# A change to a kernel

A Trainium2 kernel in raw Bass. Each change is traced through the code before it is run; then its result is given, and at the end why.

## The inputs

From the reference program:

~~~python
kernel_name = 'mk_adj_resnorm_d2_adj_r2_7d6f2f'
~~~

The reference program's inputs, by name, type and shape:

~~~text
x: float32 [2048, 512]
adj: float32 [2048, 2048]
L0_gnn_W_seq: float32 [512, 512]
L0_gnn_a1: float32 [32]
L0_gnn_a2: float32 [32]
L0_gnn_W_out: float32 [512, 512]
L0_gnn_b_out: float32 [512]
L1_gnn_W: float32 [8, 512, 64]
L1_gnn_a1: float32 [8, 64]
L1_gnn_a2: float32 [8, 64]
L1_gnn_W1: float32 [256, 512]
L1_gnn_b1: float32 [256]
L1_gnn_W2: float32 [128, 256]
L1_gnn_b2: float32 [128]
L1_gnn_W3: float32 [256, 128]
L1_gnn_b3: float32 [256]
L1_gnn_W4: float32 [512, 256]
L1_gnn_b4: float32 [512]
~~~

## The kernel

This version passes the check below. Parts that the changes do not touch are left out, as marked.

~~~python
from contextlib import ExitStack
import concourse.bass as bass
from concourse import mybir
ds = bass.ds
P = 128
N = 2048
D = 512
T = N // P
KT = D // P
PARTS = 3
UNITS = 16
FREED0 = 8
AHEAD = 4
PAIR = 2
NORM_AT = (6, 8, 10, 12)
THR_AT, HIGH_AT, MIDDLE_AT, BUILD_AT = 0, 10, 13, (4, 10, 14)
X1_LAG = 7
BANKS = 8
FIRST_PARTS = (slice(0, T // 2), slice(T // 2, T - 2), slice(T - 2, T))
FIRST_SHARES = len(FIRST_PARTS)
ADJ_SLOTS = 4
ADJ_TILE = 8
MASKS0 = 2 * T
BIG = 2.0 ** 80
SIGNS = 0x80808080
MINUS_TWO = 192.0
LIFT = 64.0
EPS = 1e-5
GROUPS = (0, 4, 8, 12, 16)
GROUPS2 = (0, 4, 8, 12, 14, 16)
class Layer:
    def __init__(self, name, heads, body_units, vector_tiles, whole_tiles, second_slots, early, masked):
        self.name = name
        self.H = heads
        self.DH = D // heads
        self.C = self.DH + 1
        self.W = heads * N // UNITS
        self.NI = self.W // P
        self.per_bank = self.NI // BANKS
        self.UH = UNITS // heads
        self.PT = T // self.UH
        self.GROUP = PARTS * self.C + PARTS * self.C % 2
        self.TILE = 2 * self.GROUP
        self.SB = body_units
        self.Q = UNITS // body_units
        self.vector_tiles, self.shared_tile = vector_tiles
        self.whole_tiles = whole_tiles
        self.EARLY, self.MASKED = early, masked
        self.scalar_tiles = [t for t in range(T) if t not in self.vector_tiles or t == self.shared_tile]
        self.split_tiles = [t for t in range(T) if t not in whole_tiles]
        self.SECOND, self.OWN_SECOND = second_slots
    def head(self, q, s):
        return self.SB // self.UH * q + s // self.UH
    def pack_slot(self, s):
        return s // self.UH % 2
    def share(self, s):
        return slice(self.half(s) * self.PT, (self.half(s) + 1) * self.PT)
    def half(self, s):
        return s % self.UH
L0 = Layer("l0", 16, 4, ((5, 9, 13), 9), (0, 1), (8, 4), 10, 12)
L1 = Layer("l1", 8, 4, ((), None), (), (8, 8), 4, 4)
LAYERS = (L0, L1)
def gat_kernel(nc, xT, x, adjT, w_seq, a1_0, a2_0, w_out, b_out, w_heads, a1_1, a2_1,
               w1T, b1, w2T, b2, w3T, b3, w4T, b4, out, rows, x1_keep):
    dt = mybir.dt
    ALU = mybir.AluOpType
    ACT = mybir.ActivationFunctionType
    X = mybir.AxisListType.X
    f32, bf16, f8, u32, u8 = dt.float32, dt.bfloat16, dt.float8e4, dt.uint32, dt.uint8
    RMAX = bass.bass_isa.ReduceOp.max
    ctx = ExitStack()
    with ctx:
        def sb(name, shape, dtype):
            return ctx.enter_context(nc.sbuf_tensor(name, shape, dtype))
        def sem(name):
            return ctx.enter_context(nc.semaphore(name))
        near8 = sb("near8", [P, T, N], f8)
        feat = sb("feat", [P, T, D], f32)
        featT = feat[:, :, :].rearrange("p t (k n) -> p t k n", k=KT)
        vals = sb("vals", [P, T, D], f32)
        w_proj = sb("w_proj", [P, 2, KT, D], f32)
        net_w = w_proj[:, :, :, :].rearrange("p i k n -> p (i k n)")
        w1_sb = net_w[:, 0:1024].rearrange("p (k n) -> p k n", k=KT)
        w4_sb = net_w[:, 1024:2048].rearrange("p (k n) -> p k n", k=2)
        w2_sb = net_w[:, 2048:2304].rearrange("p (k n) -> p k n", k=2)
        w3_sb = net_w[:, 2304:2560]
        b4_sb = net_w[:, 2560:3072]
        b1_sb = sb("b1_sb", [P, 2], f32)
# ... lines 89 to 94 left out
        BB = sb("BB", [P, T * 16 * 2], f32)
# ... lines 96 to 109 left out
        SECOND_AT = {lay.name: T * lay.W for lay in LAYERS}
        ROW_AT = {lay.name: (T + lay.OWN_SECOND) * lay.W for lay in LAYERS}
        PACK_AT = {lay.name: ROW_AT[lay.name] + 2 * 4 * lay.W for lay in LAYERS}
        ROW0, PACK0 = ROW_AT["l0"], PACK_AT["l0"]
        PROD1 = PACK_AT["l1"] + 2 * 2 * T * L1.TILE
        ARENA = max(PACK_AT["l0"] + 2 * 4 * T * L0.TILE, PROD1 + 4 * L1.PT * 2 * L1.C)
        arena = sb("arena", [P, ARENA // 4], f32)
# ... lines 117 to 121 left out
        TMP = T * D
# ... lines 123 to 129 left out
        psum = ctx.enter_context(nc.psum_tensor("psum", [P, BANKS, 512], f32))
# ... lines 131 to 135 left out
        net_in = sem("net_in")
        adj_in_done = [sem(f"adj_in_done_{i}") for i in range(ADJ_SLOTS)]
        adj_made = sem("adj_made")
        ident_step = sem("ident_step")
        dve_order = sem("dve_order")
# ... lines 141 to 144 left out
        S = {}
        for lay in LAYERS:
            for what in ("wa_made", "scores_ready", "scores_copied", "ab_ready", "bmax_part_made",
                         "bmax_made", "exps_ready", "exps_made", "a_rows_out",
                         "v_ready", "v_copied", "x_made", "hi_made", "r_made", "mid_made", "lo_made",
                         "row_loaded0", "row_loaded1", "thr_made", "step_made",
                         "compare_made", "first_made", "second_made", "mask_slots_free", "acc_ready", "acc_free",
                         "norm_order", "hid_made", "pad_made"):
                S[lay.name, what] = sem(f"{lay.name}_{what}")
# ... lines 154 to 183 left out
        def bb(lay):
            return BB[:, 0:T * lay.H * 2].rearrange("p (t h m) -> p t h m", t=T, m=2)
        def wv(lay):
            return ww[:, 0:T * lay.H * 2].rearrange("p (h t m) -> p h t m", t=T, m=2)
        def thrv(lay):
            return thr[:, 0:T * lay.H * 2].rearrange("p (h m t) -> p h m t", t=T, m=2)
        def abv(lay):
            return ab[:, 0:T * 2 * lay.H].rearrange("p (t c) -> p t c", t=T)
        def adj_slot(s):
            o = (2 * N, 3 * N, ROW0 // 4 + N, PACK0 // 4 + T * L0.TILE)[s]
            return flat[:, o:o + N]
        def width(tiles):
            return tiles.stop - tiles.start
        def firsts(lay, t, tiles=1):
            return flat.bitcast(f8)[:, t * lay.W:(t + tiles) * lay.W]
        def seconds(lay, s, t, tiles=1):
            use = (len(lay.split_tiles) * s + lay.split_tiles.index(t)) % lay.SECOND
            if use >= lay.OWN_SECOND:
                o = (use - lay.OWN_SECOND) * lay.W
                return w_proj[:, 1, :, :].rearrange("p k n -> p (k n)").bitcast(f8)[:, o:o + tiles * lay.W]
            o = SECOND_AT[lay.name] + use * lay.W
            return flat.bitcast(f8)[:, o:o + tiles * lay.W]
        def row(lay, slot):
            o = ROW_AT[lay.name] // 4 + slot * lay.W
            return flat[:, o:o + lay.W]
        prod = flat[:, PROD1 // 4:PROD1 // 4 + L1.PT * 2 * L1.C]\
            .rearrange("p (t m c) -> p t m c", t=L1.PT, m=2)
        def grouped(x):
            return x.rearrange("p (t m g) -> p t m g", t=T, m=2)
        def words(slot):
            o = PACK_AT["l0"] // 4 + slot * T * L0.TILE
            return flat[:, o:o + T * L0.TILE]
        def pack(lay, slot):
            if lay is L0:
                return grouped(words(slot).bitcast(bf16)[:, 1::2])
            o = PACK_AT["l1"] // 2 + slot * T * L1.TILE
            return grouped(flat.bitcast(bf16)[:, o:o + T * L1.TILE])
        def in_parts(lay, x):
            return x[:, :, :, 0:PARTS * lay.C].rearrange("p t m (r c) -> p t m r c", r=PARTS)
        def parts(lay, slot):
            return in_parts(lay, pack(lay, slot))
        def bank_out(lay, it, m0, m1):
            c = lay.GROUP
            o = (it % lay.per_bank) * 2 * c
            return psum[:, it // lay.per_bank, o + m0 * c:o + m1 * c]
        def near(lay, s, t):
            return near8[:, t, lay.half(s) * lay.W:(lay.half(s) + 1) * lay.W]
        def near_pair(lay, s, t):
            return near8[:, t:t + PAIR, lay.half(s) * lay.W:(lay.half(s) + 1) * lay.W]
        def v_bank(lay, t):
            return ((4, 5, 6) if lay is L0 else (6, 0, 1))[t % 3]
        BLOCK = 3
        FREED = T - BLOCK
        def slot_free(engine, gate, lay, q, s, t):
            n = lay.name
            if isinstance(q, int) and q == 0 and s == 0:
                return
            if t >= FREED:
                engine.wait_ge(S[n, "acc_ready"], BANKS * lay.SB * q + BANKS * s)
            else:
                engine.wait_ge(S[n, "mask_slots_free"],
                               FREED * lay.SB * q + (FREED * (s - 1) + max(BLOCK, t + 1) + FREED0))
            engine.sem_inc(gate, 1)
        block = ctx.enter_context(nc.Block())
        @block.sync
        def _(sp):
            def store_rows(lay):
                sp.wait_ge(S[lay.name, "scores_copied"], 1)
                for c in range(4):
                    sp.dma_start(rows[0:lay.H, c * 512:(c + 1) * 512], scT[32 * c:32 * c + lay.H, :])\
                        .then_inc(S[lay.name, "a_rows_out"], 16)
            def load_row(lay, q, s):
                units = rows[0:lay.H, :].rearrange("h (g n) -> (h g) n", g=lay.UH)
                sp.dma_start(row(lay, s), units[ds(2 * q + s, 1), :].partition_broadcast(P))\
                    .then_inc(S[lay.name, f"row_loaded{s}"], 16)
            def later_rows(lay):
                with sp.Fori(1, UNITS // 2, 1) as q:
                    for s in range(2):
                        sp.wait_ge(S[lay.name, "first_made"], 2 * T * q + (T * s - T + MASKS0))
                        load_row(lay, q, s)
            sp.dma_start(w_proj[:, 0, :, :], w_seq.rearrange("(k p) n -> p k n", p=P)).then_inc(w_in[0], 16)
            for c in range(4):
                tiles = slice(max(4 * c, 1), 4 * c + 4)
                sp.dma_start(featT[:, tiles, :, :].rearrange("p t k n -> p (t k n)"),
                             xT[:, c, D if c == 0 else 0:]).then_inc(x_in[c], 16)
            for t in range(T):
                if t >= ADJ_SLOTS:
                    sp.wait_ge(adj_made, t - ADJ_SLOTS + 1)
                sp.dma_start(adj_slot(t % ADJ_SLOTS), adjT[t * P:(t + 1) * P, :])\
                    .then_inc(adj_in_done[t % ADJ_SLOTS], 16)
            sp.wait_ge(adj_made, T)
            load_row(L0, 0, 1)
            for dst, src in ((b1_sb[:, :], b1), (b2_sb[:, :], b2), (b3_sb[:, :], b3)):
                sp.dma_start(dst, src).then_inc(const_in, 16)
            sp.wait_ge(S["l0", "v_ready"], T)
            sp.dma_start(w_proj[:, 0, :, :], w_out.rearrange("(k p) n -> p k n", p=P)).then_inc(w_in[2], 16)
            later_rows(L0)
            sp.wait_ge(S["l0", "thr_made"], UNITS)
            sp.dma_start(b_out_sb, b_out.partition_broadcast(P)).then_inc(const_in, 16)
            sp.wait_ge(S["l0", "acc_ready"], BANKS * UNITS)
            sp.dma_start(w_proj[:, 1, :, :], w_heads.rearrange("(k p) n -> p k n", p=P))\
                .then_inc(w_in[1], 16)
# ... lines 286 to 299 left out
            sp.wait_ge(x1_turned, T)
            sp.wait_ge(S["l1", "a_rows_out"], 64)
            for s in range(2):
                load_row(L1, 0, s)
            sp.wait_ge(S["l1", "v_ready"], T)
            for dst, src in ((w1_sb, w1T.rearrange("(k p) n -> p k n", p=P)),
                             (w2_sb, w2T.rearrange("(k p) n -> p k n", p=P)),
# ... lines 307 to 310 left out
            later_rows(L1)
            sp.wait_ge(S["l1", "acc_ready"], BANKS * UNITS)
            for t in range(T):
                if t >= 2:
# ... lines 315 to 324 left out
        def _(pool):
            nc.gpsimd.memset(ident[:, :], 0.0).then_inc(ident_step, 1)
            pool.wait_ge(ident_step, 1)
            nc.gpsimd.affine_select(out=ident[:, :], in_=ident[:, :], compare_op=ALU.not_equal, fill=1.0,
                                    base=0, pattern=[[-1, P]], channel_multiplier=1)\
                .then_inc(ident_step, 1)
            for lay in LAYERS:
                pool.wait_ge(S[lay.name, "bmax_part_made"], 1)
                nc.gpsimd.partition_all_reduce(bmax[:, 0:lay.H], bmax_part[:, 0:lay.H], P, RMAX)\
                    .then_inc(S[lay.name, "bmax_made"], 1)
        @block.scalar
        def _(act):
            first = featT[:, 0:4, :, :].rearrange("p t k n -> p (t k n)")
            act.dma_start(first[:, 0:D], xT[:, 0, 0:D]).then_inc(x_first, 16)
            for v, src in enumerate((a1_0, a2_0)):
                act.dma_start(a_bcs[0][:, v, :], src.partition_broadcast(P)).then_inc(a_in[0], 16)
            def exps(lay):
                n = lay.name
                act.wait_ge(S[n, "exps_ready"], 2)
                nc.scalar.activation(BB[:, 0:T * lay.H * 2], BB[:, 0:T * lay.H * 2], ACT.Exp)\
                    .then_inc(S[n, "exps_made"], 1)
                nc.scalar.activation(ww[:, 0:T * lay.H * 2], ww[:, 0:T * lay.H * 2], ACT.Exp)\
                    .then_inc(S[n, "exps_made"], 1)
            def copy_v(lay, t):
                act.wait_ge(S[lay.name, "v_ready"], t + 1)
                nc.scalar.activation(vals[:, t, :], psum[:, v_bank(lay, t), :], ACT.Copy)\
                    .then_inc(S[lay.name, "v_copied"], 1)
            def high(slot, tiles, n_made):
                act.wait_ge(S["l1", "x_made"], n_made)
                nc.scalar.activation(parts(L1, slot)[:, tiles, :, 0, :], prod[:, 0:width(tiles)],
                                     ACT.Copy).then_inc(S["l1", "hi_made"], 1)
            def middle(slot, tiles, n_made):
                act.wait_ge(S["l1", "r_made"], n_made)
                nc.scalar.activation(parts(L1, slot)[:, tiles, :, 1, :], prod[:, 0:width(tiles)],
                                     ACT.Copy).then_inc(S["l1", "mid_made"], 1)
            def compares(lay, v_left, early_share):
                n = lay.name
                mine = lay.scalar_tiles
                def compare(q, s, c):
                    t = mine[c]
                    slot_free(act, act_gate, lay, q, s, t)
                    part = slice(0, 3 * N // 4) if t == lay.shared_tile else slice(0, lay.W)
                    nc.scalar.activation(firsts(lay, t).bitcast(u8)[:, part],
                                         row(lay, s % 2)[:, part], ACT.Identity,
                                         bias=thr_unit[:, s % 2, 0, t:t + 1], scale=BIG)\
                        .then_inc(S[n, "step_made"], 1)
                def unit_in(q, s):
                    act.wait_ge(S[n, f"row_loaded{s % 2}"], 16 * (lay.SB // 2) * q + 16 * (s // 2 + 1))
                    act.wait_ge(S[n, "thr_made"], lay.SB * q + (s + 1))
                def unit(q, s, done=0):
                    if not done:
                        unit_in(q, s)
                    share = (lay.pack_slot(s + lay.UH), lay.share(s), lay.SB * q + (s + 1 + FIRST_SHARES))
                    build = lay is L1 and not (isinstance(q, int) and q == lay.Q - 1 and s >= lay.SB - lay.UH)
                    for c in range(done, len(mine)):
                        compare(q, s, c)
                        if build and mine[c] == HIGH_AT:
                            if lay.half(s) == 0 and not (isinstance(q, int) and q == 0 and s == 0):
                                act.wait_ge(S[n, "acc_ready"], BANKS * lay.SB * q + BANKS * s)
                            high(*share)
                        if build and mine[c] == MIDDLE_AT:
                            middle(*share)
                def first_parts(i):
                    if lay is L1:
                        high(0, FIRST_PARTS[i], i + 1)
                        middle(0, FIRST_PARTS[i], i + 1)
                done = 0
                for t in v_left:
                    here = early_share.get(t, 0)
                    if here and not done:
                        first_parts(0)
                        unit_in(0, 0)
                    for c in range(done, done + here):
                        if lay is L0 and mine[c] >= ADJ_TILE:
                            act.wait_ge(adj_made, T - ADJ_SLOTS + 1 + (mine[c] - ADJ_TILE) // 4)
                        compare(0, 0, c)
                    done += here
# ... lines 402 to 412 left out
            for t in range(4):
                copy_v(L0, t)
            act.wait_ge(S["l0", "scores_copied"], 1)
            for c in range(4):
                act.dma_start(rows[0:L0.H, c * 512:(c + 1) * 512], scT[32 * c:32 * c + L0.H, :])\
                    .then_inc(S["l0", "a_rows_out"], 16)
            copy_v(L0, 4)
            act.wait_ge(S["l0", "a_rows_out"], 64)
            act.dma_start(row(L0, 0), rows[0:1, :].partition_broadcast(P)).then_inc(S["l0", "row_loaded0"], 16)
            copy_v(L0, 5)
            exps(L0)
# ... lines 424 to 447 left out
            exps(L1)
            act.wait_ge(S["l1", "a_rows_out"], 64)
            act.wait_ge(x1_out, 16 * T)
            compares(L1, range(11, T), {12: 2, 13: 1, 14: 1})
            def enc_exp(t):
                act.wait_ge(min_made, t + 1)
                nc.scalar.activation(yb[:, t % 2, :], yb[:, t % 2, :], ACT.Exp).then_inc(exp_made, 1)
            def enc_copy(t):
                act.wait_ge(e_turned, t + 1)
                nc.scalar.activation(encT[:, t // 4 % 2, :, t % 4 * P:(t % 4 + 1) * P],
                                     psum[:, t % 2, :].rearrange("p (k n) -> p k n", k=KT),
                                     ACT.Copy).then_inc(e_copied, 1)
            def relu(c, i, dst, bank, bias):
                act.wait_ge(h_ready, 5 * c + i + 1)
                nc.scalar.activation(dst, psum[:, bank, :], ACT.Relu, bias=bias).then_inc(h_made, 1)
# ... lines 463 to 492 left out
        def _(dve):
            ordered = [0]
            def link(ins):
                ordered[0] += 1
                ins.then_inc(dve_order, 1)
                dve.wait_ge(dve_order, ordered[0])
            def scores_of_weights(lay, i):
                wprod, a_bc = wprods[i], a_bcs[i]
                dve.wait_ge(w_in[i], 16)
                dve.wait_ge(a_in[i], 32)
                length = lay.DH if lay is L0 else D
                groups = KT * D // length
                for v in range(2):
# ... lines 506 to 512 left out
                    if v == 0:
                        link(last)
                    else:
                        last.then_inc(S[lay.name, "wa_made"], 1)
            def copy_scores(lay):
                n = lay.name
                dve.wait_ge(S[n, "scores_ready"], 1)
                nc.vector.tensor_copy(scT, psum[:, 7, :]).then_inc(S[n, "scores_copied"], 1)
            def factors(lay):
# ... lines 522 to 529 left out
                thr_t = thrv(lay).rearrange("p h m t -> p m t h")
                nc.vector.tensor_scalar(thr_t[:, 0], b_v, BIG, None, ALU.mult)
                link(nc.vector.tensor_scalar(thr_t[:, 1], b_v, -1.0, None, ALU.mult))
                dve.wait_ge(S[n, "bmax_made"], 1)
                tv = tmp[:, 0:T * H].rearrange("p (t h) -> p t h", t=T)
# ... lines 535 to 543 left out
                nc.vector.tensor_scalar(w_t[:, 1], tw, -0.8, 0.0, ALU.mult, ALU.min)\
                    .then_inc(S[n, "exps_ready"], 1)
            def convert_adj(t):
                s = t % ADJ_SLOTS
                dve.wait_ge(adj_in_done[s], 16 * (t // ADJ_SLOTS + 1))
                nc.vector.tensor_scalar(near8[:, t, :].bitcast(u8), adj_slot(s), 0.0, MINUS_TWO,
                                        ALU.is_gt, ALU.mult).then_inc(adj_made, 1)
            def enc_min(t):
                if t >= 2:
                    dve.wait_ge(enc_made, t - 1)
                nc.vector.tensor_scalar(yb[:, t % 2, :], feat[:, t, :], 0.0, None, ALU.min)\
                    .then_inc(min_made, 1)
            def enc_end(t):
                dve.wait_ge(exp_made, t + 1)
                nc.vector.scalar_tensor_tensor(out=feat[:, t, :], in0=yb[:, t % 2, :], scalar=-1.0,
                                               in1=feat[:, t, :], op0=ALU.add, op1=ALU.max)\
                    .then_inc(enc_made, 1)
            def enc(c):
                for t in range(4 * c, 4 * c + 4):
                    enc_min(t)
                    if t > 4 * c:
                        enc_end(t - 1)
                enc_end(4 * c + 3)
            def attention(lay, part):
                n = lay.name
                mine, theirs = lay.vector_tiles, lay.scalar_tiles
                SB, UH = lay.SB, lay.UH
                def thresholds(q, s):
                    nc.vector.tensor_copy(
                        thr_unit[:, s % 2, :, :],
                        thrv(lay)[:, ds(lay.head(q, s), 1), :, :].rearrange("p o m t -> p (o m) t"))\
                        .then_inc(S[n, "thr_made"], 1)
                def build(head, slot, tiles, made, step):
                    read = parts(lay, slot)[:, tiles]
                    if lay is L0:
                        own = in_parts(L0, grouped(words(slot)))[:, tiles]
                        x, r, low = own[:, :, :, 0, :], own[:, :, :, 1, :], own[:, :, :, 2, :]
                    else:
                        x = r = prod[:, 0:width(tiles)]
                        low = read[:, :, :, 2, :]
                    if step == 0:
                        if lay is L1 and not (isinstance(made, int) and made == 1):
                            dve.wait_ge(S[n, "lo_made"], made - 1)
                        b_h = bb(lay)[:, tiles, ds(head, 1), :].rearrange("p t o m -> p t (o m)")
                        v_h = vals[:, tiles, ds(head * lay.DH, lay.DH)]
                        nc.vector.tensor_tensor(
                            x[:, :, :, 0:lay.DH],
                            v_h.unsqueeze(2).broadcast_to([P, width(tiles), 2, lay.DH]),
                            b_h.unsqueeze(3).broadcast_to([P, width(tiles), 2, lay.DH]), ALU.mult)
                        nc.vector.tensor_copy(x[:, :, :, lay.DH], b_h).then_inc(S[n, "x_made"], 1)
                    elif step == 1:
                        dve.wait_ge(S[n, "x_made" if lay is L0 else "hi_made"], made)
                        nc.vector.tensor_tensor(r, x, read[:, :, :, 0, :], ALU.subtract)\
                            .then_inc(S[n, "r_made"], 1)
                    else:
                        dve.wait_ge(S[n, "r_made" if lay is L0 else "mid_made"], made)
                        nc.vector.tensor_tensor(low, r, read[:, :, :, 1, :], ALU.subtract)\
                            .then_inc(S[n, "lo_made"], 1)
                def compare(q, s, t):
                    slot_free(dve, dve_gate, lay, q, s, t)
                    part = slice(3 * N // 4 if t == lay.shared_tile else 0, N)
                    nc.vector.tensor_scalar(firsts(lay, t).bitcast(u8)[:, part], row(lay, s % 2)[:, part],
                                            thr_unit[:, s % 2, 1, t:t + 1],
                                            255.0, ALU.is_ge, ALU.mult)\
                        .then_inc(S[n, "compare_made"], 1)
                def masks(q, s, t):
                    for u in range(t, t + PAIR):
                        if u in mine:
                            c = mine.index(u)
                            dve.wait_ge(S[n, "compare_made"], SB * len(mine) * q + (len(mine) * s + c + 1))
                    last = [u for u in range(t, t + PAIR) if u in theirs]
                    if last:
                        c = theirs.index(last[-1])
                        dve.wait_ge(S[n, "step_made"], SB * len(theirs) * q + (len(theirs) * s + c + 1))
                    tiles = firsts(lay, t, PAIR).bitcast(u32).rearrange("p (t n) -> p t n", t=PAIR)
                    nc.vector.scalar_tensor_tensor(
                        out=tiles, in0=tiles, scalar=SIGNS, in1=near_pair(lay, s, t).bitcast(u32),
                        op0=ALU.bitwise_xor, op1=ALU.bitwise_and).then_inc(S[n, "first_made"], PAIR)
                def seconds_of(q, s, t):
                    if t in lay.whole_tiles:
                        return
                    split = lay.split_tiles
                    last = t + PAIR - 1
                    back = split.index(last) - lay.SECOND
                    if back >= 0:
                        slot_free(dve, dve_gate, lay, q, s + 1, split[back])
                    else:
                        slot_free(dve, dve_gate, lay, q, s, split[back + len(split)])
                    dve.wait_ge(S[n, "first_made"], T * SB * q + (T * s + last + 1 + MASKS0))
                    dve.sem_inc(dve_gate, 1)
                    nc.vector.tensor_scalar(seconds(lay, s, t, PAIR).bitcast(u32),
                                            firsts(lay, t, PAIR).bitcast(u32),
                                            SIGNS, 1, ALU.bitwise_and, ALU.logical_shift_right)\
                        .then_inc(S[n, "second_made"], PAIR)
                c = lay.GROUP
                per = lay.per_bank * 2
                def drain_banks(q, s, b):
                    dve.wait_ge(S[n, "acc_ready"], SB * BANKS * q + (BANKS * s + b + 2))
                    nc.vector.tensor_reduce(
                        num[:, b * per * lay.C:(b + 2) * per * lay.C]
                        .rearrange("p (b g c) -> p b g c", b=2, c=lay.C),
                        psum[:, b:b + 2, 0:per * c].rearrange("p b (g k) -> p b g k", g=per)
                        [:, :, :, 0:PARTS * lay.C].rearrange("p b g (r c) -> p b g c r", r=PARTS),
                        X, ALU.add).then_inc(S[n, "acc_free"], 2)
                def normalise(q, s, step, its=None, extra=0):
                    its = its or slice(0, lay.NI)
                    count = width(its)
                    size = lay.NI * lay.C
                    nv = num[:, 0:2 * size].rearrange("p (t m c) -> p t m c", t=lay.NI, m=2)[:, its]
                    dn = den[:, 0:size].rearrange("p (t c) -> p t c", t=lay.NI)[:, its]
                    rc = rec[:, its]
                    tiles = slice(lay.half(s) * lay.NI + its.start, lay.half(s) * lay.NI + its.stop)
                    if step == 0:
                        dve.wait_ge(S[n, "acc_free"],
                                    SB * BANKS * q + (BANKS * s + its.stop // lay.per_bank + BANKS))
                        w = wv(lay)[:, ds(lay.head(q, s), 1), tiles, :].rearrange("p o t m -> p (o t) m")
                        nc.vector.tensor_tensor(nv, nv, w.unsqueeze(3).broadcast_to([P, count, 2, lay.C]),
                                                ALU.mult).then_inc(S[n, "norm_order"], 1)
                        return
                    dve.wait_ge(S[n, "norm_order"], 3 * SB * q + (3 * s + step + extra))
                    if step == 1:
                        nc.vector.tensor_tensor(dn, nv[:, :, 0, :], nv[:, :, 1, :], ALU.add)\
                            .then_inc(S[n, "norm_order"], 1)
                    elif step == 2:
                        nc.vector.reciprocal(rc, dn[:, :, lay.DH]).then_inc(S[n, "norm_order"], 1)
                    else:
                        nc.vector.tensor_tensor(
                            feat[:, tiles, ds(lay.head(q, s) * lay.DH, lay.DH)],
                            dn[:, :, 0:lay.DH], rc.unsqueeze(2).broadcast_to([P, count, lay.DH]),
                            ALU.mult).then_inc(S[n, "hid_made"], 1)
                def unit(q, s, last=False):
                    first = isinstance(q, int) and q == 0 and s == 0
                    before = (q, s - 1) if s else (q - 1, SB - 1)
                    dve.wait_ge(S[n, f"row_loaded{s % 2}"], 16 * (SB // 2) * q + 16 * (s // 2 + 1))
                    share = s + UH
                    for t in range(lay.EARLY if first else 0, T, PAIR):
                        if t == AHEAD and not first:
                            for b in range(0, BANKS, 2):
                                drain_banks(*before, b)
                        if not first or t >= lay.MASKED:
                            masks(q, s, t)
                        if not first and t in NORM_AT:
                            normalise(*before, NORM_AT.index(t))
                        if t == THR_AT and not (last and s == SB - 1):
                            thresholds(*((q, s + 1) if s + 1 < SB else (q + 1, 0)))
                        if t in BUILD_AT and not (last and share >= SB):
                            build(lay.head(q, share), lay.pack_slot(share), lay.share(s),
                                  SB * q + (s + 1 + FIRST_SHARES), BUILD_AT.index(t))
                        for u in range(t + PAIR, t + 2 * PAIR):
                            if u in mine:
                                compare(q, s, u)
                        seconds_of(q, s, t)
                def clear_pad(slot):
                    whole = grouped(words(slot)) if lay is L0 else pack(L1, slot)
                    nc.vector.memset(whole[:, :, :, PARTS * lay.C:], 0.0)\
                        .then_inc(S[n, "pad_made"], 1)
                def start():
                    dve.sem_inc(S[n, "first_made"], MASKS0)
                    dve.sem_inc(S[n, "acc_free"], BANKS)
                    thresholds(0, 0)
                def first_part(i):
                    if i == 0:
                        dve.wait_ge(S[n, "exps_made"], 2)
                        dve.wait_ge(S[n, "a_rows_out"], 64)
                        clear_pad(0)
                        if lay.whole_tiles:
                            turned = bb(lay)[:, 0:len(lay.whole_tiles), :, 1]
                            link(nc.vector.tensor_scalar(turned, turned, -1.0, None, ALU.mult))
                    dve.wait_ge(S[n, "v_copied"], FIRST_PARTS[i].stop)
                    for step in range(3):
                        build(0, 0, FIRST_PARTS[i], i + 1, step)
                def early_masks(t):
                    if t == 0:
                        dve.wait_ge(S[n, "thr_made"], 1)
                        dve.wait_ge(S[n, "row_loaded0"], 16)
                    for u in range(t + PAIR, t + 2 * PAIR):
                        if u in mine:
                            compare(0, 0, u)
                    masks(0, 0, t)
                    seconds_of(0, 0, t)
                if part == "start":
                    start()
                    return
                if lay is L0:
                    convert_adj(8)
                    early_masks(0)
                    convert_adj(9)
                    first_part(0)
                    convert_adj(10)
                    early_masks(2)
                    convert_adj(11)
                    convert_adj(12)
                    early_masks(4)
                    convert_adj(13)
                    early_masks(6)
                    convert_adj(14)
                    convert_adj(15)
                    dve.wait_ge(adj_made, T)
                    clear_pad(1)
                    early_masks(8)
                    masks(0, 0, 10)
                    first_part(1)
                    first_part(2)
                    thresholds(0, 1)
                    build(1, 1, lay.share(1), 1 + FIRST_SHARES, 0)
                else:
                    first_part(0)
                    clear_pad(1)
                    for t in range(0, lay.EARLY, PAIR):
                        early_masks(t)
                    first_part(1)
                    first_part(2)
                    thresholds(0, 1)
                for s in range(SB):
                    unit(0, s)
                with dve.Fori(1, lay.Q - 1, 1) as q:
                    for s in range(SB):
                        unit(q, s)
                for s in range(SB):
                    unit(lay.Q - 1, s, True)
                if lay is L1:
                    dve.wait_ge(S[n, "hid_made"], UNITS - 1)
                    enc(0)
                end = (lay.Q - 1, SB - 1)
                for i in range(2):
                    for b in range(i * BANKS // 2, (i + 1) * BANKS // 2, 2):
                        drain_banks(*end, b)
                    for step in range(4):
                        normalise(*end, step, slice(i * lay.NI // 2, (i + 1) * lay.NI // 2), 3 * i)
            nc.vector.memset(wa[:, 1, :, 2 * L1.H:], 0.0).then_inc(wa_cleared, 1)
            scores_of_weights(L0, 0)
            def convert(first, end):
                for t in range(first, end):
                    convert_adj(t)
            convert(0, 3)
            copy_scores(L0)
            convert(3, 4)
            factors(L0)
# ... lines 782 to 785 left out
            def y_of(t):
                dve.wait_ge(o_ready, t + 1)
                nc.vector.tensor_tensor(yb[:, t % 2, :], psum[:, 2 + t % 2, :], b_out_sb, ALU.add)\
                    .then_inc(y_made, 1)
                dve.wait_ge(y_made, t + 1)
                nc.vector.tensor_scalar(eb[:, t % 2, :], yb[:, t % 2, :], 0.0, None, ALU.min)\
                    .then_inc(m_made, 1)
            def stat(t):
                link(nc.vector.bn_stats(stats[:, t % 2, :], resid[:, t, :]))
                return nc.vector.bn_aggr(mv[:, t, :], stats[:, t % 2, :])
            def z_of(t):
                s = t % 2
                dve.wait_ge(e_made, t + 1)
                nc.vector.scalar_tensor_tensor(out=eb[:, s, :], in0=eb[:, s, :], scalar=-1.0, in1=yb[:, s, :],
                                               op0=ALU.add, op1=ALU.max).then_inc(z_order, 1)
                dve.wait_ge(z_order, t + 1)
                dve.wait_ge(resid_in[s], 16 * (t // 2 + 1))
                link(nc.vector.tensor_tensor(resid[:, t, :], eb[:, s, :], resid[:, t, :], ALU.add))
                link(stat(t))
            def variances(g, made, groups=GROUPS):
                tiles = slice(*groups[g:g + 2])
                nc.vector.tensor_scalar(std[:, tiles], mv[:, tiles, 1], EPS, None, ALU.add)\
                    .then_inc(made, 1)
            def normed(g, back, made, groups=GROUPS):
                tiles = slice(*groups[g:g + 2])
                dve.wait_ge(back, g + 1)
                link(nc.vector.reciprocal(rstd[:, tiles], std[:, tiles]))
                for t in range(tiles.start, tiles.stop):
                    nc.vector.tensor_scalar(resid[:, t, :], resid[:, t, :], mv[:, t, 0:1], rstd[:, t:t + 1],
                                            ALU.subtract, ALU.mult).then_inc(made, 1)
            for t in range(T + 1):
                if t < T:
                    y_of(t)
                if t >= 1:
                    z_of(t - 1)
                if t >= 4 and t % 4 == 0:
                    variances(t // 4 - 1, var_made)
                if t >= 6 and t % 4 == 2:
                    normed((t - 6) // 4, std_made, x1_made)
            normed(3, std_made, x1_made)
# ... lines 826 to 832 left out
            def bias_residual(t):
                dve.wait_ge(x1_back[t % 2], 16 * (t // 2 + 1))
                nc.vector.tensor_tensor(resid[:, t, :], resid[:, t, :], b4_sb, ALU.add)\
                    .then_inc(res_biased, 1)
            def final(t):
                s = t % 2
                dve.wait_ge(f_ready, t + 1)
                dve.wait_ge(res_biased, t + 1)
                nc.vector.tensor_tensor(resid[:, t, :], psum[:, 7 if s else 6, :], resid[:, t, :], ALU.add)\
                    .then_inc(f_read, 1)
                dve.wait_ge(f_read, t + 1)
                link(stat(t))
            dve.wait_ge(net_in, 80)
            for c in range(4):
                if c == 1:
                    dve.wait_ge(S["l1", "hid_made"], UNITS + 1)
                if c < 3:
                    enc(c + 1)
# ... lines 851 to 868 left out
        def _(pe):
            def scores_of(lay):
                i = LAYERS.index(lay)
                for k in range(KT):
                    for c in range(4):
                        last = nc.tensor.matmul(
                            psum[32 * c:32 * c + 32, 7, :].rearrange("p (t n) -> p t n", t=4),
                            wa[:, i, k, :], featT[:, 4 * c:4 * c + 4, k, :],
                            start=(k == 0), stop=(k == KT - 1))
                last.then_inc(S[lay.name, "scores_ready"], 1)
            def turn_scores(lay):
                pe.wait_ge(S[lay.name, "scores_copied"], 1)
                for u in range(4):
                    last = nc.tensor.transpose(psum[:, 3, u * P:(u + 1) * P],
                                               scT[:, u * P:(u + 1) * P], ident[:, :])
                last.then_inc(S[lay.name, "ab_ready"], 1)
            def v_of(lay, t):
                i = LAYERS.index(lay)
                if t >= 3:
                    pe.wait_ge(S[lay.name, "v_copied"], t - 2)
                for k in range(KT):
                    last = nc.tensor.matmul(psum[:, v_bank(lay, t), :], featT[:, t, k, :],
                                            w_proj[:, i, k, :], start=(k == 0), stop=(k == KT - 1))
                last.then_inc(S[lay.name, "v_ready"], 1)
            def attention(lay):
                n = lay.name
                SB = lay.SB
# ... lines 896 to 900 left out
                def masks_wait(q, s, t):
                    if t in lay.whole_tiles:
                        pe.wait_ge(S[n, "first_made"], T * SB * q + (T * s + t + 1 + MASKS0))
                    else:
                        split = lay.split_tiles
                        pe.wait_ge(S[n, "second_made"],
                                   len(split) * SB * q + (len(split) * s + split.index(t) + 1))
                    pe.sem_inc(pe_gate, 1)
                def products(s, t, it):
                    at = slice(it * P, (it + 1) * P)
                    first = t == 0 and it % lay.per_bank == 0
                    src = pack(lay, lay.pack_slot(s))[:, t]
                    if t in lay.whole_tiles:
                        nc.tensor.matmul(bank_out(lay, it, 0, 2),
                                         firsts(lay, t)[:, at],
                                         src.rearrange("p m c -> p (m c)"),
                                         start=first, stop=(t == T - 1), skip_group_check=True)
                        return nc.tensor.matmul(bank_out(lay, it, 1, 2), near(lay, s, t)[:, at],
                                                src[:, 1, :], start=False, stop=(t == T - 1),
                                                skip_group_check=True)
                    tiles = (firsts(lay, t), seconds(lay, s, t))
                    for i, m in enumerate((0, 1) if it % 2 == 0 else (1, 0)):
                        last = nc.tensor.matmul(bank_out(lay, it, m, m + 1), tiles[m][:, at], src[:, m, :],
# ... lines 924 to 926 left out
                for q in range(lay.Q):
                    for s in range(SB):
# ... lines 929 to 949 left out
                        if first:
                            pe.wait_ge(S[n, "lo_made"], FIRST_SHARES)
                        masks_wait(q, s, T - 1)
                        for b in range(BANKS):
# ... lines 954 to 957 left out
            def turn(t, bank, src):
                for k in range(KT):
                    last = nc.tensor.transpose(psum[:, bank, k * P:(k + 1) * P],
                                               src[:, t, k * P:(k + 1) * P], ident[:, :])
                return last
# ... lines 963 to 968 left out
            v_of(L0, 3)
            pe.wait_ge(S["l0", "wa_made"], 1)
            for c in range(1, 4):
                pe.wait_ge(x_in[c], 16)
# ... lines 973 to 978 left out
            attention(L0)
            pe.wait_ge(S["l0", "acc_free"], BANKS * UNITS + 4)
            pe.wait_ge(w_in[2], 16)
            for t in range(-1, T + X1_LAG):
                if 0 <= t + 1 < T:
                    if t + 1 in (0, T // 2):
                        pe.wait_ge(S["l0", "hid_made"], UNITS + (t + 1) // (T // 2))
                    if t >= 1:
                        pe.wait_ge(h_copied, t)
# ... lines 988 to 1000 left out
                if 0 <= t - X1_LAG < T:
                    pe.wait_ge(x1_made, t - X1_LAG + 1)
                    if t == X1_LAG:
                        pe.wait_ge(S["l0", "acc_free"], BANKS * UNITS + BANKS)
                    if t >= X1_LAG + 2:
                        pe.wait_ge(x1_copied, t - X1_LAG - 1)
# ... lines 1007 to 1011 left out
            pe.wait_ge(wa_cleared, 1)
            pe.wait_ge(S["l1", "wa_made"], 1)
            scores_of(L1)
            v_of(L1, 8)
# ... lines 1016 to 1019 left out
            attention(L1)
            pe.wait_ge(S["l1", "acc_free"], BANKS * UNITS + 2)
            def turn_enc(t):
                pe.wait_ge(enc_made, t + 1)
                if t >= 2:
                    pe.wait_ge(e_copied, t - 1)
                turn(t, t % 2, feat).then_inc(e_turned, 1)
            def out_of(t):
                pe.wait_ge(h_made, 5 * (t // 4) + 5)
                if t >= 2:
                    pe.wait_ge(f_read, t - 1)
                for k in range(2):
                    last = nc.tensor.matmul(psum[:, 7 if t % 2 else 6, :],
                                            h3T[:, k, t % 4 * P:(t % 4 + 1) * P], w4_sb[:, k, :],
                                            start=(k == 0), stop=(k == 1))
                last.then_inc(f_ready, 1)
            def others(c, *steps):
                for what, i in steps:
                    if what is out_of and c >= 1:
                        out_of(4 * c - 4 + i)
                    if what is turn_enc and c < 3:
                        turn_enc(4 * c + 4 + i)
            for t in range(4):
                turn_enc(t)
            pe.wait_ge(S["l1", "acc_free"], BANKS * UNITS + BANKS)
            pe.wait_ge(net_in, 80)
            for c in range(4):
# ... lines 1047 to 1067 left out
def kernel(x, adj, L0_gnn_W_seq, L0_gnn_a1, L0_gnn_a2, L0_gnn_W_out, L0_gnn_b_out, L1_gnn_W, L1_gnn_a1,
# ... lines 1069 to 1073 left out
    def flat(a, *shape):
        return np.ascontiguousarray(np.asarray(a)).reshape(*shape)
    def turned(a):
        return np.ascontiguousarray(np.asarray(a).T)
    def columns(a, n):
        return np.ascontiguousarray(np.asarray(a).reshape(n, 128).T)
# ... lines 1080 to 1093 left out
    args = [nc.dram_tensor(n, a.shape, mb.dt.from_np(a.dtype), kind="ExternalInput").ap()
            for n, a in arrays.items()]
    out = nc.dram_tensor("out", (T, P, D), mb.dt.float32, kind="ExternalOutput").ap()
    rows = nc.dram_tensor("rows", (16, N), mb.dt.float32).ap()
    x1_keep = nc.dram_tensor("x1_keep", (T, P, D), mb.dt.float32).ap()
# ... lines 1099 to 1102 left out
~~~

## The check

Each version is built for the chip and then run in the instruction-level simulator with its race detector on. The run must end, and the outputs must be finite and agree with the reference within bounds. A version can fail by a data race, a semaphore race, a deadlock, NaN or inf, wrong values, a read of memory that it has not written, or a refusal by the build. The simulator fills memory that was never written with NaN and refuses most reads of bytes that still belong to an earlier tile.

## Change 1, to the kernel above

~~~diff
--- before.py
+++ after.py
@@ -29,7 +29,7 @@
 GROUPS = (0, 4, 8, 12, 16)
 GROUPS2 = (0, 4, 8, 12, 14, 16)
 class Layer:
-    def __init__(self, name, heads, body_units, vector_tiles, whole_tiles, second_slots, early, masked):
+    def __init__(self, name, heads, body_units, vector_tiles, whole_tiles, second_slots, early, masked, join):
         self.name = name
         self.H = heads
         self.DH = D // heads
@@ -45,7 +45,7 @@
         self.Q = UNITS // body_units
         self.vector_tiles, self.shared_tile = vector_tiles
         self.whole_tiles = whole_tiles
-        self.EARLY, self.MASKED = early, masked
+        self.EARLY, self.MASKED, self.JOIN = early, masked, join
         self.scalar_tiles = [t for t in range(T) if t not in self.vector_tiles or t == self.shared_tile]
         self.split_tiles = [t for t in range(T) if t not in whole_tiles]
         self.SECOND, self.OWN_SECOND = second_slots
@@ -57,8 +57,8 @@
         return slice(self.half(s) * self.PT, (self.half(s) + 1) * self.PT)
     def half(self, s):
         return s % self.UH
-L0 = Layer("l0", 16, 4, ((5, 9, 13), 9), (0, 1), (8, 4), 10, 12)
-L1 = Layer("l1", 8, 4, ((), None), (), (8, 8), 4, 4)
+L0 = Layer("l0", 16, 4, ((5, 9, 13), 9), (0, 1), (8, 4), 8, 12, 4)
+L1 = Layer("l1", 8, 4, ((), None), (), (8, 8), 4, 4, 2)
 LAYERS = (L0, L1)
 def gat_kernel(nc, xT, x, adjT, w_seq, a1_0, a2_0, w_out, b_out, w_heads, a1_1, a2_1,
                w1T, b1, w2T, b2, w3T, b3, w4T, b4, out, rows, x1_keep):
@@ -228,8 +228,8 @@
             return psum[:, it // lay.per_bank, o + m0 * c:o + m1 * c]
         def near(lay, s, t):
             return near8[:, t, lay.half(s) * lay.W:(lay.half(s) + 1) * lay.W]
-        def near_pair(lay, s, t):
-            return near8[:, t:t + PAIR, lay.half(s) * lay.W:(lay.half(s) + 1) * lay.W]
+        def near_tiles(lay, s, t):
+            return near8[:, t:t + lay.JOIN, lay.half(s) * lay.W:(lay.half(s) + 1) * lay.W]
         def v_bank(lay, t):
             return ((4, 5, 6) if lay is L0 else (6, 0, 1))[t % 3]
         BLOCK = 3
@@ -607,18 +607,18 @@
                                             255.0, ALU.is_ge, ALU.mult)\
                         .then_inc(S[n, "compare_made"], 1)
                 def masks(q, s, t):
-                    for u in range(t, t + PAIR):
+                    for u in range(t, t + lay.JOIN):
                         if u in mine:
                             c = mine.index(u)
                             dve.wait_ge(S[n, "compare_made"], SB * len(mine) * q + (len(mine) * s + c + 1))
-                    last = [u for u in range(t, t + PAIR) if u in theirs]
+                    last = [u for u in range(t, t + lay.JOIN) if u in theirs]
                     if last:
                         c = theirs.index(last[-1])
                         dve.wait_ge(S[n, "step_made"], SB * len(theirs) * q + (len(theirs) * s + c + 1))
-                    tiles = firsts(lay, t, PAIR).bitcast(u32).rearrange("p (t n) -> p t n", t=PAIR)
+                    tiles = firsts(lay, t, lay.JOIN).bitcast(u32).rearrange("p (t n) -> p t n", t=lay.JOIN)
                     nc.vector.scalar_tensor_tensor(
-                        out=tiles, in0=tiles, scalar=SIGNS, in1=near_pair(lay, s, t).bitcast(u32),
-                        op0=ALU.bitwise_xor, op1=ALU.bitwise_and).then_inc(S[n, "first_made"], PAIR)
+                        out=tiles, in0=tiles, scalar=SIGNS, in1=near_tiles(lay, s, t).bitcast(u32),
+                        op0=ALU.bitwise_xor, op1=ALU.bitwise_and).then_inc(S[n, "first_made"], lay.JOIN)
                 def seconds_of(q, s, t):
                     if t in lay.whole_tiles:
                         return
@@ -676,23 +676,24 @@
                     before = (q, s - 1) if s else (q - 1, SB - 1)
                     dve.wait_ge(S[n, f"row_loaded{s % 2}"], 16 * (SB // 2) * q + 16 * (s // 2 + 1))
                     share = s + UH
-                    for t in range(lay.EARLY if first else 0, T, PAIR):
+                    for t in range(lay.EARLY if first else 0, T, lay.JOIN):
                         if t == AHEAD and not first:
                             for b in range(0, BANKS, 2):
                                 drain_banks(*before, b)
                         if not first or t >= lay.MASKED:
                             masks(q, s, t)
-                        if not first and t in NORM_AT:
-                            normalise(*before, NORM_AT.index(t))
                         if t == THR_AT and not (last and s == SB - 1):
                             thresholds(*((q, s + 1) if s + 1 < SB else (q + 1, 0)))
-                        if t in BUILD_AT and not (last and share >= SB):
-                            build(lay.head(q, share), lay.pack_slot(share), lay.share(s),
-                                  SB * q + (s + 1 + FIRST_SHARES), BUILD_AT.index(t))
-                        for u in range(t + PAIR, t + 2 * PAIR):
+                        for u in range(t + lay.JOIN, t + 2 * lay.JOIN):
                             if u in mine:
                                 compare(q, s, u)
-                        seconds_of(q, s, t)
+                        for p in range(t, t + lay.JOIN, PAIR):
+                            if not first and p in NORM_AT:
+                                normalise(*before, NORM_AT.index(p))
+                            if p in BUILD_AT and not (last and share >= SB):
+                                build(lay.head(q, share), lay.pack_slot(share), lay.share(s),
+                                      SB * q + (s + 1 + FIRST_SHARES), BUILD_AT.index(p))
+                            seconds_of(q, s, p)
                 def clear_pad(slot):
                     whole = grouped(words(slot)) if lay is L0 else pack(L1, slot)
                     nc.vector.memset(whole[:, :, :, PARTS * lay.C:], 0.0)\
@@ -716,32 +717,32 @@
                     if t == 0:
                         dve.wait_ge(S[n, "thr_made"], 1)
                         dve.wait_ge(S[n, "row_loaded0"], 16)
-                    for u in range(t + PAIR, t + 2 * PAIR):
+                    for u in range(t + lay.JOIN, t + 2 * lay.JOIN):
                         if u in mine:
                             compare(0, 0, u)
                     masks(0, 0, t)
-                    seconds_of(0, 0, t)
                 if part == "start":
                     start()
                     return
                 if lay is L0:
                     convert_adj(8)
-                    early_masks(0)
                     convert_adj(9)
                     first_part(0)
                     convert_adj(10)
-                    early_masks(2)
+                    early_masks(0)
                     convert_adj(11)
+                    seconds_of(0, 0, 2)
                     convert_adj(12)
+                    convert_adj(13)
+                    dve.wait_ge(adj_made, T - ADJ_SLOTS + 1)
                     early_masks(4)
-                    convert_adj(13)
-                    early_masks(6)
+                    seconds_of(0, 0, 4)
                     convert_adj(14)
                     convert_adj(15)
+                    seconds_of(0, 0, 6)
                     dve.wait_ge(adj_made, T)
                     clear_pad(1)
-                    early_masks(8)
-                    masks(0, 0, 10)
+                    masks(0, 0, 8)
                     first_part(1)
                     first_part(2)
                     thresholds(0, 1)
@@ -751,6 +752,7 @@
                     clear_pad(1)
                     for t in range(0, lay.EARLY, PAIR):
                         early_masks(t)
+                        seconds_of(0, 0, t)
                     first_part(1)
                     first_part(2)
                     thresholds(0, 1)
~~~

### Trace

1. Hunks in diff order.
 - `Layer` gains `join`. L0 becomes EARLY 8 (was 10), MASKED 12, JOIN 4. L1 keeps 4, 4 and gets JOIN 2.
 - `near_pair` becomes `near_tiles`, spanning `lay.JOIN` tiles of `near8`.
 - `masks` handles JOIN tiles. It touches `firsts`, `near8`, and the waits and increments of `compare_made`, `step_made`, `first_made`.
 - `unit` steps by JOIN. Thresholds and compares come first, then an inner loop over `p` does normalise, build and `seconds_of`.
 - `early_masks` compares JOIN tiles ahead and no longer calls `seconds_of`.
 - The L0 prologue is reordered, with a new wait on `adj_made` 13. In L1, `seconds_of` moves to the caller.

2. Constants for L0: W = 2048, H = 16, UH = 1, PT = 16, Q = 4. `vector_tiles` is 5, 9, 13 with 9 shared. `theirs` is 0,1,2,3,4,6,7,8,9,10,11,12,14,15. `split_tiles` is 2 to 15, 14 entries. Tile t of `firsts` is at bytes 2048t. Adjacency slot 0 is at bytes 16384 to 24576 (tiles 8 to 11) and slot 1 at 24576 to 32768 (tiles 12 to 15).

3. Operand shapes. `firsts(lay, t, 4)` is 8192 bytes, as u32 [P, 4, 512]. `near_tiles` is [P, 4, 2048] in f8, as u32 [P, 4, 512]. Both are SBUF, start at partition 0 and have 32-bit elements for the bitwise ops. The last trip t = 12 ends at tile 16, so nothing runs outside. All uses of `near_pair` printed are renamed.

4. Prologue coverage. Are all early tiles joined once?
 - `early_masks(0)` does 0 to 3, `early_masks(4)` does 4 to 7, `masks(0, 0, 8)` does 8 to 11.
 - `unit(0, 0)` runs t = 8 and 12. `t >= lay.MASKED` skips 8 and joins 12 to 15.
 - `first_made` runs 32, 36, 40, 44, 48, as T units demand.
 - Compares: 5 in `early_masks(0)`, 9 in `early_masks(4)`, 13 in unit trip 8. Each happens once and before its masks, whose `compare_made` waits are 1, 2, 3.

5. Prologue seconds. Pair 0 is whole and needs none. Pairs 2, 4, 6 are called by hand and need `first_made` 36, 38, 40. The values there are 36, 40, 40. Pairs 8 to 14 come from the inner loop, with 42 and 44 against 44, then 46 and 48 against 48. `second_made` reaches 14 as before.

6. Does compare 9 overwrite an adjacency tile still to be read? It writes tile 9, inside slot 0, whose last user is adjacency tile 12. `convert_adj(12)` and `convert_adj(13)` now precede it, and `dve.wait_ge(adj_made, T - ADJ_SLOTS + 1)` is 13, which requires conversion 12 complete. The Trainium skill says that adjacent Vector instructions do not make a dependency safe without a wait; this line supplies one. Compare 13 lies in slot 1 and follows `dve.wait_ge(adj_made, T)`. Compare 5 is at bytes 10240 to 12288, below both slots.

7. Are the `near8` tiles written and visible? Tiles 0 to 3 were converted before `factors`, whose `link` lines wait on later increments of the same queue. Tiles 4 to 7 are covered by the wait for 13. Tiles 8 to 11 are covered by the wait for 16.

8. Could the early order deadlock against Scalar?
 - `masks(0, 0, 0)` needs `step_made` 4, index of tile 3 plus one. The previous `early_masks(2)` wanted 4 at the same place.
 - `masks(0, 0, 4)` needs 7, the index of tile 7 plus one, after conversion 13. The former `early_masks(6)` wanted 7 there too.
 - `masks(0, 0, 8)` needs 11. Scalar's tiles 8 to 11 wait `adj_made` 13, already reached.
 - `first_part(0)` now precedes the first masks and waits `v_copied` 8 and `exps_made` 2. The printed Scalar lines up to there wait only on `v_ready`, `exps_ready`, rows, thresholds and `adj_made`, none fed by the delayed masks. Lines 402 to 412 and 424 to 447 are left out.

9. Build of unit 1 in the first unit. Step 0 is explicit with made = 4. Trip t = 8 contains p = 10 (step 1) and t = 12 contains p = 14 (step 2). p = 4 is outside the range, so step 0 is not doubled. `clear_pad(1)` still follows `adj_made` 16, so slot 3 in `words(1)` is free.

10. A middle unit (q, s), trip t = 0. Masks wait for Scalar's tile 3, which needs tensor progress through tile 3 of unit s-1. All masks, seconds and the pack of unit s-1 were issued in that unit, so this clears. Compare 5 needs 13(s-1)+6+8; the following `seconds_of` 2 needs split[7], tile 9, a stronger wait on the same earlier unit. `thresholds` writes the other half of `thr_unit`; its last Scalar readers, unit s-1, were covered by the tile-15 `step_made` wait.

11. Trip t = 4. `drain_banks` waits for all eight banks of unit s-1, before the four-tile masks and compare 9. So Scalar's tiles 4 to 7 have free slots. `build` step 0 at p = 4 overwrites the pack slot of unit s-1, after that drain. Normalise 0 at p = 6 waits `acc_free`, already raised by the drains.

12. Trips t = 8 and 12. Normalise 1, 2, 3 fall at p = 8, 10, 12, builds 1 and 2 at 10 and 14. Could joining ahead of seconds block?
 - `seconds_of` 10: back = 1, needs tensor progress through tile 3 of unit s. Masks to 11 and seconds 2 to 9 exist, and the accumulators were freed at t = 4.
 - 12: back = 3, tile 5. 14: back = 5, tile 7. Their seconds are issued.
 - Masks 12 to 15 need Scalar's 14 and 15, gated by `acc_ready` of unit s-1, which the drain already saw.
 The unprinted tensor lines 929 to 949 are not judged.

13. Does an early write to a `firsts` tile overtake a read by `seconds_of` of the previous unit? Scalar's `slot_free` waits on tensor completion of that tile, which waits `second_made`; whole tiles have no such read. The Vector compare uses the same gate.

14. Row reuse. The sync queue waits T(u-1)+32 before loading unit u, meaning all masks of unit u-2. The four-step increments reach these multiples exactly, after every compare that reads the row.

15. The last unit of L0. `last` suppresses thresholds and builds as before. Normalisation of the preceding unit still completes at p = 12, and the tail drains follow. `hid_made` counts are unchanged.

16. L1 with JOIN 2. The inner loop has one p equal to t. Thresholds occur at 0, normalise at 6 or later, and there are no Vector compares, so the instruction sequence is the former one. The early loop calls `seconds_of` directly after each `early_masks`.

17. Forecast. No fault follows from the printed lines. The riskiest new access is compare 9, moved into `early_masks(4)` over adjacency slot 0; the new wait for `adj_made` 13 closes it. The next risk, a cycle from joining four tiles before their seconds, is closed by the full drain at t = 4 and by the seconds already issued. The version is expected to pass, with the unprinted tensor and Scalar lines as the remaining doubt.

Verdict before the run: it passes the check (chance of passing: 86 in 100).

### Result

The version passed the check. It also gave the right result on a Trainium2 chip.

## Why change 1 passed

A near version failed with a data race:

~~~text
RaceCondition: Single-core race (core 0)
WRITE(arena) without proper synchronization with prior op READ(arena) which is DVE instruction #39, but this WRITE is only synchronized with DVE instructions through #36.
Prior Instruction I-2055 : DVE TensorScalarPtr wait:S[adj_in_done_0]>=64 out=[dt.uint8@near8_set+24576:[[32768, 128], [1, 2048]]] in=[dt.float32@arena_set+4096:[[20736, 128], [1, 2048]], 0, 192] op0=AluOpType.is_gt reverse0=False op1=AluOpType.mult reverse1=False apply_transpose=False is_tensor_scalar_addr=False is_scalar_tensor_tensor=False is_tensor_tensor_scan=False negate_second_output=False  update:S[adj_made]++1
[cut]
~~~

From that version to this one:

~~~diff
--- before.py
+++ after.py
@@ -735,4 +735,5 @@
                     convert_adj(12)
                     convert_adj(13)
+                    dve.wait_ge(adj_made, T - ADJ_SLOTS + 1)
                     early_masks(4)
                     seconds_of(0, 0, 4)
~~~

The easiest place to break was the L0 prologue. `convert_adj(12)` reads adjacency slot 0, bytes 16384 to 24576 of the arena. With `JOIN` 4, `early_masks(4)` issues `compare(0, 0, 9)`, and `slot_free` returns without a wait for `q == 0 and s == 0`. That compare writes the last quarter of `firsts` tile 9, bytes 19968 to 20480, inside the slot.

The old order had `seconds_of(0, 0, 4)` before compare 9. Its wait for `first_made` 38 covered a mask issued after `convert_adj(12)`. The new order puts `seconds_of(0, 0, 2)` ahead of `convert_adj(12)` and `seconds_of(0, 0, 4)` after compare 9, so that cover is gone.

`dve.wait_ge(adj_made, T - ADJ_SLOTS + 1)` waits for 13, thus for conversion 12. Without it the message names the read: I-2055, `near8_set+24576` (tile 12), `arena_set+4096` (slot 0), `adj_in_done_0` at 64. The writer is cut; it is likely compare 9. The sequence `masks(0, 0, 0)`, `convert_adj(11)`, `seconds_of(0, 0, 2)`, `convert_adj(12)` fits "only synchronized with DVE instructions through #36" and the read at #39, so #36 is likely that mask.

The deciding rule, that on the Vector engine a write needs proper synchronization, here a wait, covering an earlier instruction's read of the same bytes, comes from the message. The near version on a chip: not run.

The trace in hindsight. The forecast was right. Step 6 decided it: it found compare 9 over slot 0 and the wait for 13.

Step 6 is false in "do not make a dependency safe without a wait": the Trainium skill states this for a same-engine read-after-write, while here a write follows a read, so the rule comes from the message. Step 8 is false in "wait only on `v_ready`, `exps_ready`, rows, thresholds and `adj_made`": the printed Scalar code also waits on `scores_copied`, raised by the earlier `copy_scores(L0)`, so the conclusion stands. Step 10 is false in "and the pack of unit s-1 were issued in that unit": `unit` builds the pack of `share = s + UH`, so in L0 the pack of unit s-1 is built in unit s-2, or in the prologue for unit 0 (for unit 1, in the prologue and unit 0). That is earlier still, so the conclusion stands.

Steps 8, 10 and 12 rested partly on left-out Scalar or tensor lines. The passing runs settle the doubt of a hang there for the schedules run.

To carry over. When a prologue is reordered so that wider joins pull a compare earlier, check which wait had covered the last read of the reused staging slot, and whether it still stands between that read and the new write.
